# A change to a kernel

A Trainium2 kernel in raw Bass. Each change is traced through the code before it is run; then its result is given, and at the end why.

## The inputs

The reference program's inputs, by name, type and shape:

~~~text
L0_attn_x: float32 [16, 256, 128]
L0_attn_Wq: float32 [128, 128]
L0_attn_bq: float32 [128]
L0_attn_Wk: float32 [128, 128]
L0_attn_bk: float32 [128]
L0_attn_Wv: float32 [128, 128]
L0_attn_bv: float32 [128]
L0_attn_Wo: float32 [128, 128]
L0_attn_bo: float32 [128]
L0_attn_nrope_freq: float32 [1]
L0_ffn_W: float32 [128, 128]
L0_ffn_Wp: float32 [32, 128]
L0_ffn_bp: float32 [32]
L0_ffn_sim: float32 [32, 4]
L0_ffn_temp: float32 [1]
L0_ffn_Wd0: float32 [1, 128]
L0_ffn_Wu0: float32 [128, 1]
L0_ffn_Wd1: float32 [2, 128]
L0_ffn_Wu1: float32 [128, 2]
L0_ffn_Wd2: float32 [4, 128]
L0_ffn_Wu2: float32 [128, 4]
L0_ffn_Wd3: float32 [8, 128]
L0_ffn_Wu3: float32 [128, 8]
~~~

## The kernel

This version passes the check below. Parts that the changes do not touch are left out, as marked.

~~~python
import math
import numpy as np
import concourse.bass as bass
from concourse import mybir
from concourse.alu_op_type import AluOpType as ALU
from contextlib import ExitStack
F32 = mybir.dt.float32
BF16 = mybir.dt.bfloat16
F32R = mybir.dt.float32r
ACT = mybir.ActivationFunctionType
AX = mybir.AxisListType
B, T, E = 16, 256, 128
P = 128
HEADS, HD = 2, 64
ROT = 16
TILES = T // P
PAIRS = B // 2
PT = 2 * TILES
UNITS = 4
VW = E + 1
VT = HEADS * VW
STEPS = PAIRS + 4
RANKS = [1, 2, 4, 8]
EXPERTS = len(RANKS)
RANK = sum(RANKS)
FIRST = [sum(RANKS[:e]) for e in range(EXPERTS)]
PROJ = 32
RW = PROJ + 2 * RANK
ZW = RW + E
BANK = 512
ROWS = 4 * E + PROJ + 2
AT_BV, AT_BO, AT_BP, AT_TEMP, AT_FREQ = 2 * E, 3 * E, 4 * E, 4 * E + PROJ, 4 * E + PROJ + 1
QK_SCALE = HD ** -0.5
EPS = 1e-5
CLAMP_MAX = float(np.log(1.0 / 0.01))
BASE_SPAN, BASE_LOW = 3400.0, 8300.0
ANGLE_STEP = 2.0 * math.pi / (T - 1)
def layer(nc, x, w_attn, vectors, w_ffn, w_down, sim, out):
    x_d = x.rearrange("b (p j) d -> p b (j d)", j=TILES)
    out_d = out.rearrange("b (p j) d -> p b (j d)", j=TILES)
    ctx = ExitStack()
    with ctx:
        def sb(name, shape, dt=F32):
            return ctx.enter_context(nc.sbuf_tensor(name, shape, dt))
        def bank(name):
            return ctx.enter_context(nc.psum_tensor(name, [P, BANK], F32))
        def sem(name):
            return ctx.enter_context(nc.semaphore(name))
        ident, ident_r = sb("ident", [P, P]), sb("ident_r", [P, P], F32R)
        centre = sb("centre", [P, P])
        ones = sb("ones", [PROJ, PROJ])
        power, root = sb("power", [P, PT]), sb("root", [P, PT])
        eps, one, tiny = sb("eps", [P, PT]), sb("one", [P, PT]), sb("tiny", [P, PT])
        code, share = sb("code", [P, RANK]), sb("share", [P, RANK])
        w_raw, vec = sb("w_raw", [P, 4 * E]), sb("vec", [P, ROWS])
        w_qk, wo_c, turned = sb("w_qk", [P, 2 * E]), sb("wo_c", [P, E]), sb("turned", [P, 2 * P])
        w_up, w_low = sb("w_up", [P, 4 * E], F32R), sb("w_low", [P, 4 * E], F32R)
        bias_y, mean_w = sb("bias_y", [P, E]), sb("mean_w", [P, 4])
        ffn_raw, down_raw = sb("ffn_raw", [P, E + RANK]), sb("down_raw", [PROJ + RANK, E])
        w_mix, w_z = sb("w_mix", [P, ZW]), sb("w_z", [P, ZW])
        wu_raw = sb("wu_raw", [P, PT, 2, 16])
        wu_up, wu_low = sb("wu_up", [P, PT, E], F32R), sb("wu_low", [P, PT, E], F32R)
        sim_raw, sim_sq = sb("sim_raw", [PROJ, EXPERTS]), sb("sim_sq", [PROJ, EXPERTS])
        sim_n, sim_r, heat = sb("sim_n", [PROJ, EXPERTS]), sb("sim_r", [PROJ, RANK]), sb("heat", [PROJ, 2])
        bp_t, bias_b = sb("bp_t", [PROJ, P]), sb("bias_b", [P, RW])
        freq_c, pos, expo, inv_freq = sb("freq_c", [P, 4]), sb("pos", [P, TILES]), sb("expo", [P, ROT]), sb("inv_freq", [P, ROT])
        angle, waves = sb("angle", [P, 4, TILES, ROT]), sb("waves", [P, 2, TILES, ROT])
        cos_x, sin_x = sb("cos_x", [P, TILES, 4, 2, ROT]), sb("sin_x", [P, TILES, 4, 2, ROT])
        x_all, y_all = sb("x_all", [P, B * T]), sb("y_all", [P, PAIRS * PT, VW])
        v_all = sb("v_all", [P, B * TILES * VT])
        stats1, tmp1 = sb("stats1", [P, PT, 6]), sb("tmp1", [P, 3, PT])
        ve1, mean1, rs1, nm1 = sb("ve1", [P, 2, PT]), sb("mean1", [P, 2, PT]), sb("rs1", [P, 2, PT]), sb("nm1", [P, 2, PT])
        xn, xn_up, xn_low = sb("xn", [P, PT, E]), sb("xn_up", [P, PT, P], F32R), sb("xn_low", [P, PT, P], F32R)
        qk, turn, qk_t = sb("qk", [P, PT, 4, HD]), sb("turn", [P, 2, TILES * 4, 2, ROT]), sb("qk_t", [P, 2, 2, T])
        neg_max = sb("neg_max", [P, UNITS, TILES])
        probs, probs_t = sb("probs", [P, UNITS, TILES, T]), sb("probs_t", [P, UNITS, TILES, T])
        den = sb("den", [P, UNITS, TILES])
        sq_y, var_y, rsy = sb("sq_y", [P, PT, VW]), sb("var_y", [P, PT]), sb("rsy", [P, PT])
        stats2, tmp2, ve2 = sb("stats2", [P, PT, 6]), sb("tmp2", [P, 3, PT]), sb("ve2", [P, PT])
        std2, least2, eps2 = sb("std2", [P, PT]), sb("least2", [P, PT]), sb("eps2", [P, PT])
        x2_t, bias_s, route = sb("x2_t", [P, PT, P]), sb("bias_s", [P, PT, RW]), sb("route", [P, PT, RW])
        proj_sq, norm2, inv_norm = sb("proj_sq", [P, PT, PROJ]), sb("norm2", [P, PT]), sb("inv_norm", [P, PT])
        top, below, logit, expl = sb("top", [P, PT]), sb("below", [P, PT, RANK]), sb("logit", [P, PT, RANK]), sb("expl", [P, PT, RANK])
        total, key, key_top = sb("total", [P, PT]), sb("key", [P, PT, RANK]), sb("key_top", [P, PT])
        picked, gate = sb("picked", [P, PT, RANK]), sb("gate", [P, PT, RANK])
        gated, gated_t = sb("gated", [P, PT, 2, 16], F32R), sb("gated_t", [P, P], F32R)
        sq_z, var_z, rsz = sb("sq_z", [P, PT, E]), sb("var_z", [P, PT]), sb("rsz", [P, PT])
        ps_s0 = bank("ps_s0")
        ps_s1 = bank("ps_s1")
        ps_a = bank("ps_a")
        ps_b = bank("ps_b")
        ps_c = bank("ps_c")
        ps_d = bank("ps_d")
        ps_z0, ps_z1 = bank("ps_z0"), bank("ps_z1")
        ps_s = (ps_s0, ps_s1)
        unit_bank = (ps_a, ps_b, ps_c, ps_a)
        qkv_bank = (ps_b, ps_d, ps_c, ps_d)
        qkt_bank = (ps_s1, ps_c)
        ps_z = [z[:, 0:2 * ZW].rearrange("p (t c) -> p t c", t=2) for z in (ps_z0, ps_z1)]
        x_loaded, stored = sem("x_loaded"), sem("stored")
        vec_loaded, attn_loaded, ffn_loaded = sem("vec_loaded"), sem("attn_loaded"), sem("ffn_loaded")
        pool_consts, dve_consts = sem("pool_consts"), sem("dve_consts")
        fold_mm, turned_out, fold_link, w_up_ready, front_ready = (
            sem("fold_mm"), sem("turned_out"), sem("fold_link"), sem("w_up_ready"), sem("front_ready"))
# ... lines 105 to 107 left out
        heat_in, heat_ready, sim_norm = sem("heat_in"), sem("heat_ready"), sem("sim_norm")
        post_mm, post_dve, post_link = sem("post_mm"), sem("post_dve"), sem("post_link")
        link1, var1, pool1, rstd1 = sem("link1"), sem("var1"), sem("pool1"), sem("rstd1")
        xn_ready, xt_done, xt_out, xt_low = sem("xn_ready"), sem("xt_done"), sem("xt_out"), sem("xt_low")
# ... lines 112 to 119 left out
        squared, norm_ready, inv_norm_ready = sem("squared"), sem("norm_ready"), sem("inv_norm_ready")
        route_link, logits_ready, exps_ready, gated_ready = (
            sem("route_link"), sem("logits_ready"), sem("exps_ready"), sem("gated_ready"))
        dt_done, dt_out, z_done, varz, eps_z, rstdz = (
            sem("dt_done"), sem("dt_out"), sem("z_done"), sem("varz"), sem("eps_z"), sem("rstdz"))
        out_ready = sem("out_ready")
        def has(n):
            return 0 <= n < PAIRS
        def rows(n, t):
            return slice(n * PT * E + t * E, n * PT * E + (t + 1) * E)
        PASSES = range(-1, PAIRS + 2)
        block = ctx.enter_context(nc.Block())
# ... lines 132 to 148 left out
        def _(pool):
            pool.memset(ident[:, :], 0.0).then_inc(pool_consts, 1)
            pool.iota(pos[:, :], pattern=[[1, TILES]], base=0, channel_multiplier=TILES,
                      allow_small_or_imprecise_dtypes=True).then_inc(rope_link, 1)
            pool.iota(expo[:, :], pattern=[[1, ROT]], base=0, channel_multiplier=0,
                      allow_small_or_imprecise_dtypes=True).then_inc(rope_link, 1)
            pool.wait_ge(pool_consts, 1)
            pool.affine_select(out=ident[:, :], in_=ident[:, :], compare_op=ALU.not_equal, fill=1.0,
                               base=0, pattern=[[-1, P]], channel_multiplier=1).then_inc(pool_consts, 1)
            pool.memset(one[:, :], 1.0)
            pool.memset(eps[:, :], EPS)
            pool.memset(tiny[:, :], 1e-24)
            pool.memset(root[:, :], 0.5)
            pool.memset(power[:, :], -0.5).then_inc(pool_consts, 1)
            pool.memset(v_all[:, :].rearrange("p (t c) -> p t c", c=VW)[:, :, E:VW], 1.0)
            pool.memset(y_all[:, :, E:VW], (EPS * E) ** 0.5).then_inc(pool_consts, 1)
            pool.memset(wu_raw[:, :, :, :], 0.0)
            pool.memset(gated[:, :, :, :].bitcast(F32), 0.0)
            pool.memset(wu_up[:, :, :].bitcast(F32), 0.0)
            pool.memset(wu_low[:, :, :].bitcast(F32), 0.0).then_inc(pool_consts, 1)
            pool.wait_ge(pool_consts, 5)
            pool.tensor_copy(ident_r[:, :], ident[:, :]).then_inc(pool_consts, 1)
            def norm_rows(n):
                k = n % 2
                pool.wait_ge(var1, n + 1)
                pool.tensor_tensor(rs1[:, k, :], ve1[:, k, :], power[:, :], ALU.pow).then_inc(pool1, 1)
            def norm_shift(n):
                k = n % 2
                pool.wait_ge(pool1, 2 * n + 1)
                pool.tensor_tensor(nm1[:, k, :], mean1[:, k, :], rs1[:, k, :], ALU.mult).then_inc(pool1, 1)
                pool.wait_ge(pool1, 2 * n + 2)
                pool.tensor_tensor(nm1[:, k, :], nm1[:, k, :], one[:, :], ALU.add).then_inc(rstd1, 1)
            def rope(n, b):
                if n == 0 and b == 0:
# ... lines 183 to 195 left out
            def inverse_lengths(n):
                pool.wait_ge(norm_ready, n + 1)
                pool.tensor_tensor(inv_norm[:, :], norm2[:, :], power[:, :], ALU.pow).then_inc(inv_norm_ready, 1)
            def factors_y(n):
                pool.wait_ge(vary, 2 * n + 2)
                pool.tensor_tensor(rsy[:, :], var_y[:, :], power[:, :], ALU.pow).then_inc(rstdy, 1)
            def factors_z(n):
                pool.wait_ge(varz, n + 1)
                pool.tensor_tensor(var_z[:, :], var_z[:, :], eps2[:, :], ALU.add).then_inc(eps_z, 1)
                pool.wait_ge(eps_z, n + 1)
                pool.tensor_tensor(rsz[:, :], var_z[:, :], power[:, :], ALU.pow).then_inc(rstdz, 1)
            def deviation(n):
                pool.wait_ge(var2, n + 1)
                pool.tensor_tensor(std2[:, :], ve2[:, :], root[:, :], ALU.pow).then_inc(std_ready, 1)
            def scaled_guards(n):
                pool.tensor_tensor(eps2[:, :], ve2[:, :], eps[:, :], ALU.mult)
                pool.tensor_tensor(least2[:, :], ve2[:, :], tiny[:, :], ALU.mult).then_inc(least_ready, 1)
            norm_rows(0)
            norm_shift(0)
            pool.wait_ge(rope_link, 6)
            pool.tensor_tensor(inv_freq[:, :], freq_c[:, 3:4].to_broadcast([P, ROT]), expo[:, :], ALU.pow).then_inc(inv_ready, 1)
            for a in PASSES:
                if has(a - 2):
                    inverse_lengths(a - 2)
                if has(a - 1):
# ... lines 221 to 227 left out
                if a == 0:
                    pool.wait_ge(post_link, 2)
                    pool.tensor_tensor(sim_n[:, :], sim_sq[:, :], power[0:PROJ, 0:EXPERTS], ALU.pow).then_inc(sim_norm, 1)
                if has(a - 2):
# ... lines 232 to 239 left out
        def _(act):
            act.dma_start(vec[:, :], vectors.partition_broadcast(P)).then_inc(vec_loaded, 16)
            act.dma_start(ffn_raw[:, :], w_ffn).then_inc(ffn_loaded, 16)
            act.dma_start(down_raw[:, :], w_down).then_inc(ffn_loaded, 16)
            act.dma_start(sim_raw[:, :], sim).then_inc(ffn_loaded, 16)
            act.wait_ge(vec_loaded, 16)
            act.activation(freq_c[:, 1:2], vec[:, AT_FREQ:AT_FREQ + 1], ACT.Exp, scale=-1.0).then_inc(rope_link, 1)
            def turned_weights():
                act.wait_ge(fold_mm, 1)
                act.activation(turned[:, :], ps_z0[:, 0:2 * P], ACT.Copy).then_inc(turned_out, 1)
            def normalise_first():
                act.wait_ge(rstd1, 1)
                for t in range(PT):
                    act.activation(xn[:, t, :], x_all[:, rows(0, t)], ACT.Identity,
                                   bias=nm1[:, 0, t:t + 1], scale=rs1[:, 0, t:t + 1]).then_inc(xn_ready, 1)
            def normalise(n):
                for t in (2, 3):
                    act.activation(xn[:, t, :], x_all[:, rows(n, t)], ACT.Identity,
                                   bias=nm1[:, n % 2, t:t + 1], scale=rs1[:, n % 2, t:t + 1]).then_inc(xn_ready, 1)
            def rows_up(n):
                act.wait_ge(xt_done, n + 1)
                act.activation(xn_up[:, :, :].rearrange("p t c -> p (t c)"), ps_b[:, :], ACT.Copy).then_inc(xt_out, 1)
            def qk_copy(n, t):
                act.wait_ge(qkv_done, n * 4 + t + 1)
                act.activation(qk[:, t, :, :].rearrange("p g c -> p (g c)"), qkv_bank[t][:, 0:2 * E], ACT.Copy).then_inc(qk_out, 1)
            def v_copy(n, t):
                if n == 0 and t == 0:
                    act.wait_ge(pool_consts, 4)
                at = (n * PT + t) * VT
                act.activation(v_all[:, at:at + VT].rearrange("p (h c) -> p h c", h=HEADS)[:, :, 0:E],
                               qkv_bank[t][:, 2 * E:4 * E].rearrange("p (h c) -> p h c", h=HEADS), ACT.Copy).then_inc(v_out, 1)
            def qkt_copy(n, b):
                act.wait_ge(qkt_done, n * 2 + b + 1)
                act.activation(qk_t[:, b, :, :], qkt_bank[b][:, :].rearrange("p (a t) -> p a t", a=2), ACT.Copy).then_inc(qkt_out, 1)
            def exps(n, u):
                act.wait_ge(max_ready, n * 4 + u + 1)
                for j in range(TILES):
                    last = act.activation(probs[:, u, j, :], ps_s[u % 2][:, j * T:(j + 1) * T], ACT.Exp,
                                          bias=neg_max[:, u, j:j + 1])
                last.then_inc(probs_ready, 1)
            def probs_copy(n, u):
                act.wait_ge(pt_done, n * 4 + u + 1)
                act.activation(probs_t[:, u, :, :], unit_bank[u][:, :].rearrange("p (a t) -> p a t", a=TILES), ACT.Copy).then_inc(pt_out, 1)
            def variance_y(n, b):
                act.wait_ge(y_ready, n * 4 + 2 * b + 2)
                for t in (2 * b, 2 * b + 1):
                    last = act.activation(sq_y[:, t, :], y_all[:, n * PT + t, :], ACT.Square, scale=E ** -0.5,
                                          accum_out=var_y[:, t:t + 1])
                last.then_inc(vary, 1)
            def x2_copy(n):
                act.wait_ge(x2t_done, n + 1)
                act.activation(x2_t[:, :, :].rearrange("p t c -> p (t c)"), ps_s0[:, :], ACT.Copy).then_inc(x2t_out, 1)
            def squares(n):
                act.wait_ge(route_ready, 2 * n + 2)
                act.activation(proj_sq[:, :, :], route[:, :, 0:PROJ], ACT.Square).then_inc(squared, 1)
            def expert_exps(n):
                act.wait_ge(logits_ready, n + 1)
                act.activation(expl[:, :, :], logit[:, :, :], ACT.Exp).then_inc(exps_ready, 1)
            def gated_copy(n):
                act.wait_ge(dt_done, n + 1)
                act.activation(gated_t[:, :], ps_d[:, 0:P], ACT.Copy).then_inc(dt_out, 1)
            def variance_z(n):
                for t in range(PT):
                    act.wait_ge(z_done, n * 2 + t // 2 + 1)
                    last = act.activation(sq_z[:, t, :], ps_z[t // 2][:, t % 2, RW:ZW], ACT.Square, scale=E ** -0.5,
                                          accum_out=var_z[:, t:t + 1])
                last.then_inc(varz, 1)
# ... lines 307 to 366 left out
        def _(dve):
# ... lines 368 to 372 left out
            last.then_inc(dve_consts, 1)
            dve.wait_ge(pool_consts, 2)
            dve.tensor_scalar(centre[:, :], ident[:, :], -1.0 / E, None, ALU.add).then_inc(dve_consts, 1)
            links = {}
            def link(ins, chain, least=0):
                links[chain] = max(links.get(chain, 0), least) + 1
                ins.then_inc(chain, 1)
                dve.wait_ge(chain, links[chain])
            def stats(n, t):
                if t == 0:
                    dve.wait_ge(x_loaded, (n + 1) * 16)
                ins = dve.bn_stats(stats1[:, t, :], x_all[:, rows(n, t)])
                if t == PT - 1:
                    ins.then_inc(link1, 1)
            def gap(n):
                dve.wait_ge(link1, n * 3 + 1)
                dve.tensor_tensor(tmp1[:, 0, :], stats1[:, :, 1], stats1[:, :, 4], ALU.subtract).then_inc(link1, 1)
                dve.scalar_tensor_tensor(tmp1[:, 1, :], stats1[:, :, 2], EPS * E, stats1[:, :, 5], ALU.add, ALU.add)
            def mean(n):
                dve.wait_ge(link1, n * 3 + 2)
                dve.scalar_tensor_tensor(mean1[:, n % 2, :], tmp1[:, 0, :], -0.5, stats1[:, :, 4], ALU.mult, ALU.subtract)
                dve.scalar_tensor_tensor(tmp1[:, 2, :], tmp1[:, 0, :], 0.25, tmp1[:, 0, :], ALU.mult, ALU.mult).then_inc(link1, 1)
            def variance(n):
                dve.wait_ge(link1, n * 3 + 3)
                dve.scalar_tensor_tensor(ve1[:, n % 2, :], tmp1[:, 1, :], 1.0 / E, tmp1[:, 2, :], ALU.mult, ALU.add).then_inc(var1, 1)
            def normalise(n, half):
                if half == 0:
                    dve.wait_ge(rstd1, n + 1)
                for t in (2 * half, 2 * half + 1):
                    dve.tensor_scalar(xn[:, t, :], x_all[:, rows(n, t)], rs1[:, n % 2, t:t + 1], nm1[:, n % 2, t:t + 1],
                                      ALU.mult, ALU.add).then_inc(xn_ready, 1)
            def rows_low(n):
                dve.wait_ge(xt_out, n + 1)
                dve.tensor_tensor(xn_low[:, :, :].rearrange("p t c -> p (t c)"), ps_b[:, :],
                                  xn_up[:, :, :].rearrange("p t c -> p (t c)").bitcast(F32), ALU.subtract).then_inc(xt_low, 1)
            def row_max(n, u):
                dve.wait_ge(scores_done, n * 4 + u + 1)
                dve.tensor_reduce(neg_max[:, u, :], ps_s[u % 2][:, :].rearrange("p (j k) -> p j k", j=TILES),
                                  AX.X, ALU.max, negate=True).then_inc(max_ready, 1)
            def weights_sum(n, u):
                dve.wait_ge(pv_done, n * 4 + u + 1)
                dve.reciprocal(den[:, u, :], unit_bank[u][:, 0:TILES * VW].rearrange("p (j c) -> p j c", j=TILES)[:, :, E]).then_inc(den_ready, 1)
            def add_head(n, u, j):
                b, h = u // 2, u % 2
                if n == 0 and u == 0 and j == 0:
                    dve.wait_ge(pool_consts, 4)
                dve.wait_ge(den_ready, n * 4 + u + 1)
                y = y_all[:, n * PT + 2 * b + j, 0:E]
                ins = dve.scalar_tensor_tensor(y, unit_bank[u][:, j * VW:j * VW + E], den[:, u, j:j + 1],
                                               bias_y[:, :] if h == 0 else y, ALU.mult, ALU.add)
                if j == TILES - 1:
                    ins.then_inc(y_ready, 1)
            def residual_y(n, t):
                dve.wait_ge(rstdy, n + 1)
                dve.scalar_tensor_tensor(x_all[:, rows(n, t)], y_all[:, n * PT + t, 0:E], rsy[:, t:t + 1],
                                         x_all[:, rows(n, t)], ALU.mult, ALU.add).then_inc(x2_ready, 1)
            def stats_2(n, t):
                dve.wait_ge(x2_ready, n * 4 + t + 1)
                ins = dve.bn_stats(stats2[:, t, :], x_all[:, rows(n, t)])
                if t == PT - 1:
                    ins.then_inc(link2, 1)
            def gap_2(n):
                dve.wait_ge(link2, n * 3 + 1)
                dve.tensor_tensor(tmp2[:, 0, :], stats2[:, :, 1], stats2[:, :, 4], ALU.subtract).then_inc(link2, 1)
            def square_2(n):
                dve.wait_ge(link2, n * 3 + 2)
                dve.scalar_tensor_tensor(tmp2[:, 1, :], stats2[:, :, 2], EPS * E, stats2[:, :, 5], ALU.add, ALU.add)
                dve.scalar_tensor_tensor(tmp2[:, 2, :], tmp2[:, 0, :], 0.25, tmp2[:, 0, :], ALU.mult, ALU.mult).then_inc(link2, 1)
            def variance_2(n):
                dve.wait_ge(link2, n * 3 + 3)
                dve.scalar_tensor_tensor(ve2[:, :], tmp2[:, 1, :], 1.0 / E, tmp2[:, 2, :], ALU.mult, ALU.add).then_inc(var2, 1)
            def scaled_bias(n):
                dve.wait_ge(std_ready, n + 1)
                dve.tensor_tensor(bias_s[:, :, :], bias_b[:, :].unsqueeze(1).to_broadcast([P, PT, RW]),
                                  std2[:, :].unsqueeze(2).to_broadcast([P, PT, RW]), ALU.mult).then_inc(scaled, 1)
            def add_bias(n, k):
                dve.wait_ge(scaled, n + 1)
                dve.wait_ge(r_done, n * 2 + k + 1)
                dve.tensor_tensor(route[:, 2 * k:2 * k + 2, :], ps_z[k][:, :, 0:RW],
                                  bias_s[:, 2 * k:2 * k + 2, :], ALU.add).then_inc(route_ready, 1)
            def rank_wide(row):
                return row[:, :].unsqueeze(2).to_broadcast([P, PT, RANK])
            def top_logit(n):
                dve.wait_ge(route_ready, n * 2 + 2)
                dve.tensor_reduce(top[:, :], route[:, :, PROJ + RANK:RW], AX.X, ALU.max).then_inc(route_link, 1)
            def square_sum(n):
                dve.wait_ge(squared, n + 1)
                dve.tensor_reduce(norm2[:, :], proj_sq[:, :, :], AX.X, ALU.add).then_inc(route_link, 1)
            def length(n):
                dve.wait_ge(least_ready, n + 1)
                dve.wait_ge(route_link, n * 10 + 2)
                dve.tensor_tensor(norm2[:, :], norm2[:, :], least2[:, :], ALU.max).then_inc(norm_ready, 1)
            def below_top(n):
                dve.wait_ge(route_link, n * 10 + 1)
                dve.tensor_tensor(below[:, :, :], route[:, :, PROJ + RANK:RW], rank_wide(top), ALU.subtract).then_inc(route_link, 1)
            def keys(n):
                dve.wait_ge(route_link, n * 10 + 3)
                dve.scalar_tensor_tensor(key[:, :, :], below[:, :, :], 0.0,
                                         code[:, :].unsqueeze(1).to_broadcast([P, PT, RANK]), ALU.is_ge, ALU.mult).then_inc(route_link, 1)
            def top_key(n):
                dve.wait_ge(route_link, n * 10 + 4)
                dve.tensor_reduce(key_top[:, :], key[:, :, :], AX.X, ALU.max).then_inc(route_link, 1)
            def logits(n):
                dve.wait_ge(inv_norm_ready, n + 1)
                dve.tensor_tensor(logit[:, :, :], below[:, :, :], rank_wide(inv_norm), ALU.mult).then_inc(logits_ready, 1)
            def is_top(n):
                dve.wait_ge(route_link, n * 10 + 5)
                dve.tensor_tensor(key[:, :, :], key[:, :, :], rank_wide(key_top), ALU.is_equal).then_inc(route_link, 1)
            def shares(n):
                dve.wait_ge(exps_ready, n + 1)
                dve.tensor_tensor(expl[:, :, :], expl[:, :, :], share[:, :].unsqueeze(1).to_broadcast([P, PT, RANK]), ALU.mult).then_inc(route_link, 1)
            def pick(n):
                dve.wait_ge(route_link, n * 10 + 6)
                dve.tensor_tensor(picked[:, :, :], key[:, :, :], route[:, :, PROJ:PROJ + RANK], ALU.mult)
            def sum_exps(n):
                dve.wait_ge(route_link, n * 10 + 7)
                dve.tensor_reduce(total[:, :], expl[:, :, :], AX.X, ALU.add).then_inc(route_link, 1)
            def invert_sum(n):
                dve.wait_ge(route_link, n * 10 + 8)
                dve.reciprocal(total[:, :], total[:, :]).then_inc(route_link, 1)
            def gates(n):
                dve.wait_ge(route_link, n * 10 + 9)
                dve.tensor_tensor(gate[:, :, :], picked[:, :, :], rank_wide(total), ALU.mult).then_inc(route_link, 1)
            def gates_up(n):
                dve.wait_ge(route_link, n * 10 + 10)
                dve.tensor_copy(gated[:, :, 0, 0:RANK], gate[:, :, :]).then_inc(gated_ready, 1)
            def gates_low(n):
                dve.wait_ge(gated_ready, n * 2 + 1)
                dve.tensor_tensor(gated[:, :, 1, 0:RANK], gate[:, :, :], gated[:, :, 0, 0:RANK].bitcast(F32),
                                  ALU.subtract).then_inc(gated_ready, 1)
            def residual_z(n, t):
                if t == 0:
                    dve.wait_ge(rstdz, n + 1)
                dve.scalar_tensor_tensor(x_all[:, rows(n, t)], ps_z[t // 2][:, t % 2, RW:ZW], rsz[:, t:t + 1],
                                         x_all[:, rows(n, t)], ALU.mult, ALU.add).then_inc(out_ready, 1)
            def later_weights(part):
                if part == 0:
                    dve.wait_ge(ffn_loaded, 48)
                    dve.wait_ge(pool_consts, 6)
                    link(dve.tensor_tensor(sim_sq[:, :], sim_raw[:, :], sim_raw[:, :], ALU.mult), post_link)
                    dve.tensor_copy(wu_raw[:, :, :, 0:RANK].rearrange("p t h c -> p (t h) c"),
                                    ffn_raw[:, E:E + RANK].unsqueeze(1).to_broadcast([P, 2 * PT, RANK])).then_inc(post_dve, 1)
                elif part == 1:
                    dve.wait_ge(post_mm, 1)
                    link(dve.tensor_scalar(sim_sq[:, :], ps_z1[0:PROJ, P:P + EXPERTS], 1e-24, None, ALU.max), post_link)
                    dve.tensor_copy(bp_t[:, :], ps_z1[0:PROJ, 0:P])
                    dve.tensor_copy(w_mix[:, RW:ZW], ps_z0[:, 0:E])
                    dve.tensor_copy(w_mix[:, 0:PROJ + RANK], ps_z0[:, E:E + PROJ + RANK]).then_inc(post_dve, 1)
                elif part == 2:
                    dve.wait_ge(post_mm, 2)
                    for t in range(PT):
                        rr = slice(32 * t, 32 * t + 32)
                        last = dve.tensor_copy(wu_up[rr, t, :], ps_z0[rr, 0:E])
                    link(last, post_link)
                    for t in range(PT):
                        rr = slice(32 * t, 32 * t + 32)
                        last = dve.tensor_tensor(wu_low[rr, t, :], ps_z0[rr, 0:E], wu_up[rr, t, :].bitcast(F32), ALU.subtract)
                    last.then_inc(post_dve, 1)
                elif part == 3:
                    dve.wait_ge(sim_norm, 1)
                    dve.wait_ge(heat_ready, 1)
                    link(dve.tensor_tensor(sim_n[:, :], sim_raw[:, :], sim_n[:, :], ALU.mult), post_link)
                    for x_, r in enumerate(RANKS):
                        last = dve.tensor_scalar(sim_r[:, FIRST[x_]:FIRST[x_] + r], sim_n[:, x_:x_ + 1].to_broadcast([PROJ, r]),
                                                 heat[:, 0:1], None, ALU.mult)
                    last.then_inc(post_dve, 1)
                elif part == 4:
                    dve.wait_ge(post_mm, 3)
                    dve.tensor_copy(bias_b[:, PROJ + RANK:RW], ps_z1[:, RANK:2 * RANK])
                    dve.tensor_copy(bias_b[:, 0:PROJ], vec[:, AT_BP:AT_BP + PROJ])
                    dve.tensor_copy(w_mix[:, PROJ + RANK:RW], ps_z1[:, 0:RANK]).then_inc(post_dve, 1)
                else:
                    dve.wait_ge(post_mm, 4)
                    dve.tensor_copy(w_z[:, :], ps_z0[:, 0:ZW]).then_inc(post_dve, 1)
            for t in range(PT):
                stats(0, t)
# ... lines 549 to 552 left out
            links[rope_link] = 3
            link(dve.tensor_scalar(freq_c[:, 2:3], freq_c[:, 1:2], 1.0, None, ALU.add), rope_link)
            link(dve.reciprocal(freq_c[:, 2:3], freq_c[:, 2:3]), rope_link)
            dve.tensor_scalar(expo[:, :], expo[:, :], -1.0 / ROT, None, ALU.mult)
            link(dve.tensor_scalar(freq_c[:, 3:4], freq_c[:, 2:3], BASE_SPAN, BASE_LOW, ALU.mult, ALU.add), rope_link)
            dve.wait_ge(attn_loaded, 16)
            link(dve.tensor_reduce(mean_w[:, 0:1], w_raw[:, 3 * E:4 * E], AX.X, ALU.add), fold_link)
            link(dve.tensor_scalar(mean_w[:, 0:1], mean_w[:, 0:1], 1.0 / E, None, ALU.mult), fold_link)
            link(dve.tensor_scalar(wo_c[:, :], w_raw[:, 3 * E:4 * E], mean_w[:, 0:1], None, ALU.subtract), fold_link)
            dve.wait_ge(fold_mm, 2)
            link(dve.scalar_tensor_tensor(w_qk[:, :], vec[:, 0:2 * E], 1.0 / E, ps_a[:, 0:2 * E], ALU.mult, ALU.add), fold_link)
            dve.tensor_scalar(w_up[:, 0:E], w_qk[:, 0:E], QK_SCALE, None, ALU.mult)
            dve.tensor_copy(w_up[:, E:2 * E], w_qk[:, E:2 * E]).then_inc(w_up_ready, 1)
            dve.wait_ge(w_up_ready, 1)
            dve.scalar_tensor_tensor(w_low[:, 0:E], w_qk[:, 0:E], QK_SCALE, w_up[:, 0:E].bitcast(F32), ALU.mult, ALU.subtract)
            dve.tensor_tensor(w_low[:, E:2 * E], w_qk[:, E:2 * E], w_up[:, E:2 * E].bitcast(F32), ALU.subtract)
            dve.wait_ge(fold_mm, 3)
            folded = ((slice(2 * E, 3 * E), ps_z1[:, 0:E]), (slice(3 * E, 4 * E), ps_z0[:, 0:E]))
            for cols, src in folded:
                last = dve.tensor_copy(w_up[:, cols], src)
            last.then_inc(w_up_ready, 1)
            dve.wait_ge(w_up_ready, 2)
            for cols, src in folded:
                last = dve.tensor_tensor(w_low[:, cols], src, w_up[:, cols].bitcast(F32), ALU.subtract)
            last.then_inc(front_ready, 1)
            rows_low(0)
# ... lines 579 to 604 left out
            for a in PASSES:
# ... lines 606 to 608 left out
                if nxt and a >= 0:
                    rows_low(a + 1)
                if done:
                    top_logit(a - 2)
                    square_sum(a - 2)
                if now:
                    row_max(a, 0)
                if done:
                    length(a - 2)
                if last_:
                    weights_sum(a - 1, 3)
                if done:
                    below_top(a - 2)
                if last_:
# ... lines 623 to 628 left out
                if a == 1:
                    later_weights(5)
                if done:
                    keys(a - 2)
                if has(a + 3):
                    stats(a + 3, 0)
                if done:
                    top_key(a - 2)
                    logits(a - 2)
                    is_top(a - 2)
                if has(a + 3):
                    stats(a + 3, 1)
                    stats(a + 3, 2)
                if done:
                    shares(a - 2)
                    pick(a - 2)
                if has(a + 3):
                    stats(a + 3, 3)
                if done:
                    sum_exps(a - 2)
                if last_:
                    residual_y(a - 1, 0)
                if done:
                    invert_sum(a - 2)
                if has(a + 3):
                    gap(a + 3)
                if done:
                    gates(a - 2)
                if has(a + 3):
                    mean(a + 3)
                if done:
                    gates_up(a - 2)
                if has(a + 3):
                    variance(a + 3)
                if done:
                    gates_low(a - 2)
                if now:
                    row_max(a, 2)
                if last_:
                    residual_y(a - 1, 1)
                    residual_y(a - 1, 2)
                if now:
                    row_max(a, 3)
                    weights_sum(a, 0)
                if a == 0:
                    later_weights(2)
                if last_:
                    stats_2(a - 1, 0)
# ... lines 677 to 698 left out
                if far:
                    normalise(a + 2, 0)
                if done:
                    residual_z(a - 2, 0)
                    residual_z(a - 2, 1)
                    residual_z(a - 2, 2)
                if done:
                    residual_z(a - 2, 3)
                if now:
# ... lines 708 to 723 left out
        def _(pe):
            def turn_x(n):
                pe.wait_ge(xn_ready, 4 * n + 4)
                if n >= 2:
                    pe.wait_ge(y_ready, 4 * (n - 2) + 2)
                elif n == 1:
                    pe.wait_ge(v_out, 1)
                for t in range(PT):
                    last = pe.transpose(ps_b[:, t * P:(t + 1) * P], xn[:, t, :], ident[:, :])
                last.then_inc(xt_done, 1)
            def project_qkv(n, t, bank_free):
                pe.wait_ge(xt_low, n + 1)
                pe.wait_ge(*bank_free)
                q = qkv_bank[t]
                pe.matmul(q[:, :], xn_low[:, t, :], w_up[:, :], start=True, stop=False)
                pe.matmul(q[:, :], xn_up[:, t, :], w_low[:, :], start=False, stop=False)
                pe.matmul(q[:, :], xn_up[:, t, :], w_up[:, :], start=False, stop=True).then_inc(qkv_done, 1)
            def turn_qk(n, b, bank_free):
                pe.wait_ge(rope_done, n * 2 + b + 1)
                pe.wait_ge(*bank_free)
                for a_ in range(2):
                    for j in range(TILES):
                        last = pe.transpose(qkt_bank[b][:, a_ * T + j * P:a_ * T + (j + 1) * P],
                                            qk[:, 2 * b + j, 2 * a_:2 * a_ + 2, :].rearrange("p g c -> p (g c)"), ident[:, :])
                last.then_inc(qkt_done, 1)
            def scores(n, b, bank_free):
                pe.wait_ge(qkt_out, n * 2 + b + 1)
                pe.wait_ge(*bank_free)
                for j in range(TILES):
                    for h in range(HEADS):
                        r = slice(h * HD, (h + 1) * HD)
                        last = pe.matmul(ps_s[h][:, j * T:(j + 1) * T], qk_t[r, b, 0, j * P:(j + 1) * P],
                                         qk_t[r, b, 1, :], start=True, stop=True)
                        if j == TILES - 1:
                            last.then_inc(scores_done, 1)
            def turn_probs(n, u, bank_free):
                pe.wait_ge(probs_ready, n * 4 + u + 1)
                pe.wait_ge(*bank_free)
                for i in range(TILES):
                    for j in range(TILES):
                        last = pe.transpose(unit_bank[u][:, i * T + j * P:i * T + (j + 1) * P],
                                            probs[:, u, j, i * P:(i + 1) * P], ident[:, :])
                last.then_inc(pt_done, 1)
            def weigh(n, u):
                b, h = u // 2, u % 2
                pe.wait_ge(pt_out, n * 4 + u + 1)
                for j in range(TILES):
                    for i in range(TILES):
                        at = (n * PT + 2 * b + i) * VT + h * VW
                        last = pe.matmul(unit_bank[u][:, j * VW:(j + 1) * VW], probs_t[:, u, i, j * P:(j + 1) * P],
                                         v_all[:, at:at + VW], start=(i == 0), stop=(i == TILES - 1))
                last.then_inc(pv_done, 1)
            def turn_x2(n):
                pe.wait_ge(x2_ready, 4 * n + 4)
                if has(n + 1):
                    pe.wait_ge(probs_ready, 4 * (n + 1) + 3)
                else:
                    pe.wait_ge(x2t_out, n)
                for t in range(PT):
                    last = pe.transpose(ps_s0[:, t * P:(t + 1) * P], x_all[:, rows(n, t)], ident[:, :])
                last.then_inc(x2t_done, 1)
            def project_z(n, k):
                if n == 0:
                    pe.wait_ge(post_dve, 6)
                else:
                    pe.wait_ge(out_ready, 4 * (n - 1) + 2 * k + 2)
                pe.wait_ge(x2t_out, n + 1)
                for t in range(2):
                    last = pe.matmul(ps_z[k][:, t, :], x2_t[:, 2 * k + t, :], w_z[:, :], start=(t == 0), stop=False,
                                     skip_group_check=True)
                last.then_inc(r_done, 1)
            def turn_gated(n, bank_free):
                pe.wait_ge(gated_ready, 2 * n + 2)
                pe.wait_ge(*bank_free)
                pe.transpose(ps_d[:, 0:P].bitcast(F32R), gated[:, :, :, :].rearrange("p t h c -> p (t h c)"),
                             ident_r[:, :]).then_inc(dt_done, 1)
            def low_rank(n):
                pe.wait_ge(dt_out, n + 1)
                for k in range(2):
                    for wu in (wu_up, wu_low):
                        last = pe.matmul(ps_z[k][:, :, RW:ZW], gated_t[:, :], wu[:, 2 * k:2 * k + 2, :],
                                         start=False, stop=True, skip_group_check=True)
                    last.then_inc(z_done, 1)
            def later_weights(part):
                if part == 0:
                    pe.wait_ge(post_link, 1)
                    pe.wait_ge(front_ready, 1)
                    pe.matmul(ps_z1[0:PROJ, P:P + EXPERTS], ones[:, :], sim_sq[:, :], start=True, stop=True)
                    pe.transpose(ps_z1[0:PROJ, 0:P], vec[:, AT_BP:AT_BP + PROJ], ident[:, :])
                    pe.matmul(ps_z0[:, 0:E], ffn_raw[:, 0:E], centre[:, :], start=True, stop=True)
                    pe.transpose(ps_z0[:, E:E + PROJ + RANK], down_raw[:, :],
                                 ident[0:PROJ + RANK, 0:PROJ + RANK]).then_inc(post_mm, 1)
                elif part == 1:
                    pe.wait_ge(post_dve, 2)
                    pe.matmul(ps_z0[:, 0:E], wu_raw[:, :, :, :].rearrange("p t h c -> p (t h c)"), centre[:, :],
                              start=True, stop=True).then_inc(post_mm, 1)
                elif part == 2:
                    pe.wait_ge(post_dve, 4)
                    pe.matmul(ps_z1[:, 0:RANK], down_raw[0:PROJ, :], sim_r[:, :], start=True, stop=True)
                    pe.matmul(ps_z1[:, RANK:2 * RANK], bp_t[:, :], sim_r[:, :], start=True, stop=True).then_inc(post_mm, 1)
                else:
                    pe.wait_ge(post_dve, 5)
                    pe.matmul(ps_z0[:, 0:ZW], centre[:, :], w_mix[:, :], start=True, stop=True).then_inc(post_mm, 1)
            pe.wait_ge(dve_consts, 2)
            pe.wait_ge(attn_loaded, 16)
            pe.matmul(ps_z0[:, 0:P], w_raw[:, 2 * E:3 * E], centre[:, :], start=True, stop=True)
            pe.wait_ge(vec_loaded, 16)
            pe.transpose(ps_z0[:, P:2 * P], vec[:, AT_BV:AT_BV + E], ident[:, :]).then_inc(fold_mm, 1)
            pe.matmul(ps_a[:, 0:2 * E], centre[:, :], w_raw[:, 0:2 * E], start=True, stop=True).then_inc(fold_mm, 1)
            pe.wait_ge(turned_out, 1)
            pe.wait_ge(fold_link, 3)
            pe.matmul(ps_z1[:, 0:E], turned[0:HD, 0:P], wo_c[0:HD, :], start=True, stop=True)
            pe.matmul(ps_z0[:, 0:E], turned[HD:2 * HD, 0:P], wo_c[HD:2 * HD, :], start=True, stop=True)
            pe.matmul(ps_s0[:, 0:E], turned[:, P:2 * P], wo_c[:, :], start=True, stop=True).then_inc(fold_mm, 1)
            turn_x(0)
            pe.wait_ge(front_ready, 1)
            for a in PASSES:
                now, nxt, last_, done = has(a), has(a + 1), has(a - 1), has(a - 2)
                if now:
                    turn_qk(a, 1, (y_ready, 4 * (a - 1) + 3) if last_ else (v_out, 3))
# ... lines 844 to 855 left out
                if a == 0:
                    later_weights(1)
                if done:
                    turn_gated(a - 2, (v_out, 4 * (a + 1) + 2) if nxt else (v_out, 4 * PAIRS) if now else (dt_out, a - 2))
                if now:
                    weigh(a, 0)
                if done:
                    low_rank(a - 2)
                if now:
# ... lines 865 to 891 left out
def kernel(**inputs):
    import concourse.bacc as bacc
    from concourse.bass_utils import run_bass_kernel_spmd
    def attn(n):
        return np.asarray(inputs["L0_attn_" + n])
    def ffn(n):
        return np.asarray(inputs["L0_ffn_" + n])
# ... lines 899 to 907 left out
    args = [nc.dram_tensor(name, a.shape, mybir.dt.from_np(a.dtype), kind="ExternalInput").ap() for name, a in arrays.items()]
    out = nc.dram_tensor("out", (B, T, E), F32, kind="ExternalOutput").ap()
# ... lines 910 to 913 left out
~~~

## The check

Each version is built for the chip and then run in the instruction-level simulator with its race detector on. The run must end, and the outputs must be finite and agree with the reference within bounds. A version can fail by a data race, a semaphore race, a deadlock, NaN or inf, wrong values, a read of memory that it has not written, or a refusal by the build. The simulator fills memory that was never written with NaN and refuses most reads of bytes that still belong to an earlier tile.

## Change 1, to the kernel above

~~~diff
--- before.py
+++ after.py
@@ -25,6 +25,7 @@
 RANK = sum(RANKS)
 FIRST = [sum(RANKS[:e]) for e in range(EXPERTS)]
 PROJ = 32
+LANE = P // PT
 RW = PROJ + 2 * RANK
 ZW = RW + E
 BANK = 512
@@ -46,7 +47,7 @@
             return ctx.enter_context(nc.psum_tensor(name, [P, BANK], F32))
         def sem(name):
             return ctx.enter_context(nc.semaphore(name))
-        ident, ident_r = sb("ident", [P, P]), sb("ident_r", [P, P], F32R)
+        ident = sb("ident", [P, P])
         centre = sb("centre", [P, P])
         ones = sb("ones", [PROJ, PROJ])
         power, root = sb("power", [P, PT]), sb("root", [P, PT])
@@ -58,8 +59,7 @@
         bias_y, mean_w = sb("bias_y", [P, E]), sb("mean_w", [P, 4])
         ffn_raw, down_raw = sb("ffn_raw", [P, E + RANK]), sb("down_raw", [PROJ + RANK, E])
         w_mix, w_z = sb("w_mix", [P, ZW]), sb("w_z", [P, ZW])
-        wu_raw = sb("wu_raw", [P, PT, 2, 16])
-        wu_up, wu_low = sb("wu_up", [P, PT, E], F32R), sb("wu_low", [P, PT, E], F32R)
+        wu_raw, wu_z = sb("wu_raw", [P, PT, LANE]), sb("wu_z", [P, PT, E])
         sim_raw, sim_sq = sb("sim_raw", [PROJ, EXPERTS]), sb("sim_sq", [PROJ, EXPERTS])
         sim_n, sim_r, heat = sb("sim_n", [PROJ, EXPERTS]), sb("sim_r", [PROJ, RANK]), sb("heat", [PROJ, 2])
         bp_t, bias_b = sb("bp_t", [PROJ, P]), sb("bias_b", [P, RW])
@@ -82,8 +82,8 @@
         proj_sq, norm2, inv_norm = sb("proj_sq", [P, PT, PROJ]), sb("norm2", [P, PT]), sb("inv_norm", [P, PT])
         top, below, logit, expl = sb("top", [P, PT]), sb("below", [P, PT, RANK]), sb("logit", [P, PT, RANK]), sb("expl", [P, PT, RANK])
         total, key, key_top = sb("total", [P, PT]), sb("key", [P, PT, RANK]), sb("key_top", [P, PT])
-        picked, gate = sb("picked", [P, PT, RANK]), sb("gate", [P, PT, RANK])
-        gated, gated_t = sb("gated", [P, PT, 2, 16], F32R), sb("gated_t", [P, P], F32R)
+        picked = sb("picked", [P, PT, RANK])
+        gated, gated_t = sb("gated", [P, PT, LANE]), sb("gated_t", [P, P])
         sq_z, var_z, rsz = sb("sq_z", [P, PT, E]), sb("var_z", [P, PT]), sb("rsz", [P, PT])
         ps_s0 = bank("ps_s0")
         ps_s1 = bank("ps_s1")
@@ -162,12 +162,9 @@
             pool.memset(power[:, :], -0.5).then_inc(pool_consts, 1)
             pool.memset(v_all[:, :].rearrange("p (t c) -> p t c", c=VW)[:, :, E:VW], 1.0)
             pool.memset(y_all[:, :, E:VW], (EPS * E) ** 0.5).then_inc(pool_consts, 1)
-            pool.memset(wu_raw[:, :, :, :], 0.0)
-            pool.memset(gated[:, :, :, :].bitcast(F32), 0.0)
-            pool.memset(wu_up[:, :, :].bitcast(F32), 0.0)
-            pool.memset(wu_low[:, :, :].bitcast(F32), 0.0).then_inc(pool_consts, 1)
-            pool.wait_ge(pool_consts, 5)
-            pool.tensor_copy(ident_r[:, :], ident[:, :]).then_inc(pool_consts, 1)
+            pool.memset(wu_raw[:, :, :], 0.0)
+            pool.memset(gated[:, :, :], 0.0)
+            pool.memset(wu_z[:, :, :], 0.0).then_inc(pool_consts, 1)
             def norm_rows(n):
                 k = n % 2
                 pool.wait_ge(var1, n + 1)
@@ -460,46 +457,39 @@
                 dve.tensor_reduce(norm2[:, :], proj_sq[:, :, :], AX.X, ALU.add).then_inc(route_link, 1)
             def length(n):
                 dve.wait_ge(least_ready, n + 1)
-                dve.wait_ge(route_link, n * 10 + 2)
+                dve.wait_ge(route_link, n * 9 + 2)
                 dve.tensor_tensor(norm2[:, :], norm2[:, :], least2[:, :], ALU.max).then_inc(norm_ready, 1)
             def below_top(n):
-                dve.wait_ge(route_link, n * 10 + 1)
+                dve.wait_ge(route_link, n * 9 + 1)
                 dve.tensor_tensor(below[:, :, :], route[:, :, PROJ + RANK:RW], rank_wide(top), ALU.subtract).then_inc(route_link, 1)
             def keys(n):
-                dve.wait_ge(route_link, n * 10 + 3)
+                dve.wait_ge(route_link, n * 9 + 3)
                 dve.scalar_tensor_tensor(key[:, :, :], below[:, :, :], 0.0,
                                          code[:, :].unsqueeze(1).to_broadcast([P, PT, RANK]), ALU.is_ge, ALU.mult).then_inc(route_link, 1)
             def top_key(n):
-                dve.wait_ge(route_link, n * 10 + 4)
+                dve.wait_ge(route_link, n * 9 + 4)
                 dve.tensor_reduce(key_top[:, :], key[:, :, :], AX.X, ALU.max).then_inc(route_link, 1)
             def logits(n):
                 dve.wait_ge(inv_norm_ready, n + 1)
                 dve.tensor_tensor(logit[:, :, :], below[:, :, :], rank_wide(inv_norm), ALU.mult).then_inc(logits_ready, 1)
             def is_top(n):
-                dve.wait_ge(route_link, n * 10 + 5)
+                dve.wait_ge(route_link, n * 9 + 5)
                 dve.tensor_tensor(key[:, :, :], key[:, :, :], rank_wide(key_top), ALU.is_equal).then_inc(route_link, 1)
             def shares(n):
                 dve.wait_ge(exps_ready, n + 1)
                 dve.tensor_tensor(expl[:, :, :], expl[:, :, :], share[:, :].unsqueeze(1).to_broadcast([P, PT, RANK]), ALU.mult).then_inc(route_link, 1)
             def pick(n):
-                dve.wait_ge(route_link, n * 10 + 6)
+                dve.wait_ge(route_link, n * 9 + 6)
                 dve.tensor_tensor(picked[:, :, :], key[:, :, :], route[:, :, PROJ:PROJ + RANK], ALU.mult)
             def sum_exps(n):
-                dve.wait_ge(route_link, n * 10 + 7)
+                dve.wait_ge(route_link, n * 9 + 7)
                 dve.tensor_reduce(total[:, :], expl[:, :, :], AX.X, ALU.add).then_inc(route_link, 1)
             def invert_sum(n):
-                dve.wait_ge(route_link, n * 10 + 8)
+                dve.wait_ge(route_link, n * 9 + 8)
                 dve.reciprocal(total[:, :], total[:, :]).then_inc(route_link, 1)
             def gates(n):
-                dve.wait_ge(route_link, n * 10 + 9)
-                dve.tensor_tensor(gate[:, :, :], picked[:, :, :], rank_wide(total), ALU.mult).then_inc(route_link, 1)
-            def gates_up(n):
-                dve.wait_ge(route_link, n * 10 + 10)
-                dve.tensor_copy(gated[:, :, 0, 0:RANK], gate[:, :, :]).then_inc(gated_ready, 1)
-            def gates_low(n):
-                dve.wait_ge(gated_ready, n * 2 + 1)
-                dve.tensor_tensor(gated[:, :, 1, 0:RANK], gate[:, :, :], gated[:, :, 0, 0:RANK].bitcast(F32),
-                                  ALU.subtract).then_inc(gated_ready, 1)
+                dve.wait_ge(route_link, n * 9 + 9)
+                dve.tensor_tensor(gated[:, :, 0:RANK], picked[:, :, :], rank_wide(total), ALU.mult).then_inc(gated_ready, 1)
             def residual_z(n, t):
                 if t == 0:
                     dve.wait_ge(rstdz, n + 1)
@@ -508,10 +498,10 @@
             def later_weights(part):
                 if part == 0:
                     dve.wait_ge(ffn_loaded, 48)
-                    dve.wait_ge(pool_consts, 6)
+                    dve.wait_ge(pool_consts, 5)
                     link(dve.tensor_tensor(sim_sq[:, :], sim_raw[:, :], sim_raw[:, :], ALU.mult), post_link)
-                    dve.tensor_copy(wu_raw[:, :, :, 0:RANK].rearrange("p t h c -> p (t h) c"),
-                                    ffn_raw[:, E:E + RANK].unsqueeze(1).to_broadcast([P, 2 * PT, RANK])).then_inc(post_dve, 1)
+                    dve.tensor_copy(wu_raw[:, :, 0:RANK],
+                                    ffn_raw[:, E:E + RANK].unsqueeze(1).to_broadcast([P, PT, RANK])).then_inc(post_dve, 1)
                 elif part == 1:
                     dve.wait_ge(post_mm, 1)
                     link(dve.tensor_scalar(sim_sq[:, :], ps_z1[0:PROJ, P:P + EXPERTS], 1e-24, None, ALU.max), post_link)
@@ -521,12 +511,8 @@
                 elif part == 2:
                     dve.wait_ge(post_mm, 2)
                     for t in range(PT):
-                        rr = slice(32 * t, 32 * t + 32)
-                        last = dve.tensor_copy(wu_up[rr, t, :], ps_z0[rr, 0:E])
-                    link(last, post_link)
-                    for t in range(PT):
-                        rr = slice(32 * t, 32 * t + 32)
-                        last = dve.tensor_tensor(wu_low[rr, t, :], ps_z0[rr, 0:E], wu_up[rr, t, :].bitcast(F32), ALU.subtract)
+                        rr = slice(LANE * t, LANE * (t + 1))
+                        last = dve.tensor_copy(wu_z[rr, t, :], ps_z0[rr, 0:E])
                     last.then_inc(post_dve, 1)
                 elif part == 3:
                     dve.wait_ge(sim_norm, 1)
@@ -656,12 +642,7 @@
                     gates(a - 2)
                 if has(a + 3):
                     mean(a + 3)
-                if done:
-                    gates_up(a - 2)
-                if has(a + 3):
                     variance(a + 3)
-                if done:
-                    gates_low(a - 2)
                 if now:
                     row_max(a, 2)
                 if last_:
@@ -793,17 +774,15 @@
                                      skip_group_check=True)
                 last.then_inc(r_done, 1)
             def turn_gated(n, bank_free):
-                pe.wait_ge(gated_ready, 2 * n + 2)
+                pe.wait_ge(gated_ready, n + 1)
                 pe.wait_ge(*bank_free)
-                pe.transpose(ps_d[:, 0:P].bitcast(F32R), gated[:, :, :, :].rearrange("p t h c -> p (t h c)"),
-                             ident_r[:, :]).then_inc(dt_done, 1)
+                pe.transpose(ps_d[:, 0:P], gated[:, :, :].rearrange("p t c -> p (t c)"), ident[:, :]).then_inc(dt_done, 1)
             def low_rank(n):
                 pe.wait_ge(dt_out, n + 1)
                 for k in range(2):
-                    for wu in (wu_up, wu_low):
-                        last = pe.matmul(ps_z[k][:, :, RW:ZW], gated_t[:, :], wu[:, 2 * k:2 * k + 2, :],
-                                         start=False, stop=True, skip_group_check=True)
-                    last.then_inc(z_done, 1)
+                    r = slice(2 * k * LANE, 2 * (k + 1) * LANE)
+                    pe.matmul(ps_z[k][:, :, RW:ZW], gated_t[r, :], wu_z[r, 2 * k:2 * k + 2, :],
+                              start=False, stop=True, skip_group_check=True).then_inc(z_done, 1)
             def later_weights(part):
                 if part == 0:
                     pe.wait_ge(post_link, 1)
@@ -815,7 +794,7 @@
                                  ident[0:PROJ + RANK, 0:PROJ + RANK]).then_inc(post_mm, 1)
                 elif part == 1:
                     pe.wait_ge(post_dve, 2)
-                    pe.matmul(ps_z0[:, 0:E], wu_raw[:, :, :, :].rearrange("p t h c -> p (t h c)"), centre[:, :],
+                    pe.matmul(ps_z0[:, 0:E], wu_raw[:, :, :].rearrange("p t c -> p (t c)"), centre[:, :],
                               start=True, stop=True).then_inc(post_mm, 1)
                 elif part == 2:
                     pe.wait_ge(post_dve, 4)
~~~

### Trace

1. The diff in order.
 - Adds `LANE = 128 // 4 = 32`.
 - Drops `ident_r`, `wu_up`, `wu_low` and `gate`. `wu_raw` and `gated` become fp32 [128, 4, 32], `gated_t` becomes fp32, and `wu_z` [128, 4, 128] is new.
 - Pool: fewer memsets. `pool.wait_ge(pool_consts, 5)` and the `ident_r` copy go, so `pool_consts` ends at 5.
 - DVE: the `route_link` stride goes from 10 to 9. `gates` writes `gated` and increments `gated_ready`; `gates_up` and `gates_low` go.
 - `later_weights`: part 0 waits 5, and part 2 makes one set of copies with no link.
 - PE: `turn_gated` waits n + 1. `low_rank` does one K = 64 matmul per bank. The weight matmul reads the new `wu_raw` shape.

2. `route_link` recounted. The increments are top_logit 1, square_sum 2, below_top 3, keys 4, top_key 5, is_top 6, shares 7, sum_exps 8, invert_sum 9. The waits are length 2, below_top 1, keys 3, top_key 4, is_top 5, pick 6, sum_exps 7, invert_sum 8, gates 9. For n = 0 the total is 9. For n = 3, top_logit brings it to 28 and `below_top` waits 28. For n = 7 the last wait is 72 and the total is 72. `pick` has no increment, but sum_exps and invert_sum follow it on the same in-order queue, and `gates` waits for invert_sum's increment, as before. The count closes.

3. `gated_ready`: one increment per n, and PE waits n + 1, so n = 0 needs 1 and n = 7 needs 8. Could `gates(n)` overwrite `gated` while PE still transposes n-1? The transpose gives `dt_done`, ACT gives `dt_out`, `low_rank` gives `z_done`, ACT gives `varz`, Pool gives `rstdz`, and DVE's `residual_z(n-1, 0)` waits `rstdz` one pass before `gates(n)`. Ordered.

4. Layout. `wu_raw` flattened has columns 32t + c, filled for c < 15 and zero for the rest. The matmul with `centre` therefore puts row c of the centred weight at output row 32t + c. `wu_z[rr, t, :]` takes rows 32t to 32t+31, and its other blocks stay zero from the memset. `gated` flattened gives the same rows after the transpose, and its columns 15 to 31 are zero. For k = 0, r = 0:64 meets blocks t = 0, 1. For k = 1, r = 64:128 meets t = 2, 3. Products across tokens meet zeros. Values are right, with fp32 replacing the split pair.

5. Legality of `low_rank`. `gated_t[r, :]` is [64, 128], `wu_z[r, 2k:2k+2, :]` is 256 moving columns, and both start at partition 0 or 64. `ps_z[k][:, :, RW:ZW]` spans columns 62..189 and 252..379 of one bank. Do the two row tiles share a bank? k = 0 writes `ps_z0` and k = 1 writes `ps_z1`, so no. The earlier full-height `project_z` into the same bank is separated by r_done, route_ready, gated_ready, dt_done and dt_out. The `has_written` bits of all 380 columns were set by `project_z` (start only at t = 0), so start=False accumulates. `z_done` still rises twice per n.

6. `turn_gated`: `gated`, `ident` and `ps_d` are all fp32. PE has `ident` through `dve_consts` 2, which follows DVE's wait for `pool_consts` 2. Closed.

7. `later_weights`. Part 0 waits `pool_consts` 5, which is the increment on the `wu_z` memset. The `wu_raw` and `gated` memsets precede it on Pool, the same arrangement as before. Part 2: PE waits `post_dve` 2, DVE waits `post_mm` 2, and one `post_dve` increment remains, so `project_z`'s 6 stands. The lost `post_link` increment only shifts `links`, which is computed. The printed absolute waits on it are 1 and 2, both before part 2.

8. The wait removed from Pool. Which later Pool reads did `pool.wait_ge(pool_consts, 5)` cover besides `ident`? The increments are ident memset 1, affine_select 2, `power` memset 3, `y_all` memset 4, last memset 5. Waiting for 5 therefore also waited for `power`, `one`, `eps`, `tiny` and `root`. The next Pool compute is `norm_rows(0)`: `pool.wait_ge(var1, n + 1)`, then `pool.tensor_tensor(rs1..., ve1..., power[:, :], ALU.pow)`. It reads `power`, which Pool wrote six instructions earlier.

9. Does `var1` carry that order indirectly? `var1` comes from DVE `variance(0)`. DVE's only printed Pool wait before it is `dve.wait_ge(pool_consts, 2)`, met by affine_select, which precedes the `power` memset. `stats` waits `x_loaded`, a load, and `link1` is DVE's own. Lines 368 to 372 and 549 to 552 of DVE are left out; no printed line supplies a wait for 3. The remaining Pool waits before this read are only `pool_consts` 1.

10. Does Pool's queue order make the read safe? The Trainium skill's GPSIMD page says that completion does not hold back the next Pool instruction, and that a hazard arises when another core wrote the partitions. Here each core reads its own 16 partitions of `power`, so that silicon case does not directly apply. The check is a race detector, though. The printed code puts an own-engine wait before several other dependent Pool reads: `pool.wait_ge(pool_consts, 1)` stands before affine_select even with two iotas between, and `norm_shift` waits `pool1`, `factors_z` waits `eps_z`. DVE does the same with `link1`, `link2` and `route_link`. Before the change the `power` read had such a wait, and now it has none.

11. The other constants: `one` is read in `norm_shift(0)` after `pool1` 2, an increment by Pool instructions issued after the memset, so it is covered once in-order completion is granted. `eps`, `tiny` and `root` are read later, behind such waits too. The bare access is `power` in `norm_rows(0)`.

12. Weighing. Arithmetic, counts, banks and liveness close. The one open place is the `power` memset against `norm_rows(0)`: no printed semaphore orders write and read once the wait for 5 is gone. It is met very early and on every schedule if the detector asks for completion order within Pool. The doubt is whether it does, and what the omitted DVE lines wait for. The forecast is a data race on `power`, held with moderate confidence.

Verdict before the run: it fails with a data race (chance of passing: 42 in 100).

### Result

The version failed with a data race.

~~~text
RaceCondition: Single-core race (core 0)
READ(power) without proper synchronization with prior op WRITE(power) which is Pool instruction #14, but this READ is only synchronized with Pool instructions through #9.
Prior Instruction I-100 :  PL Memset out=[dt.float32@power_set:[[4, 128], [1, 4]]] mode=Const constant=3204448256  update:S[pool_consts]++1
Current Instruction I-107 :  PL TensorTensor wait:S[var1]>=1 out=[dt.float32@rs1_set:[[8, 128], [1, 4]]] in=[dt.float32@ve1_set:[[8, 128], [1, 4]], dt.float32@power_set:[[4, 128], [1, 4]]] op=AluOpType.pow  update:S[pool1]++1
~~~

## Trying a fix

Steps 8 to 10 found it. I-100 is the `power` memset, Pool instruction #14, the third increment of `pool_consts`; I-107 is `norm_rows(0)`, ordered only through #9. The deleted `pool.wait_ge(pool_consts, 5)` supplied that order, so the wait returns without the `ident_r` copy.

~~~diff
--- before.py
+++ after.py
@@ -166,4 +166,5 @@
             pool.memset(gated[:, :, :], 0.0)
             pool.memset(wu_z[:, :, :], 0.0).then_inc(pool_consts, 1)
+            pool.wait_ge(pool_consts, 5)
             def norm_rows(n):
                 k = n % 2
~~~

The wait counts all five increments, each issued earlier on Pool, so it cannot deadlock and leaves no uncounted increment. It orders the memsets of `power`, `one`, `eps`, `tiny` and `root` before their Pool reads. No count changes. The remaining risk is a second fault that this early stop hid, in the `route_link` stride of 9 or the 64-row matmuls of `low_rank`; both recount cleanly in the printed lines. Chance of passing: 90 in 100.

The patched version passed the check.

The run confirms that the restored wait removes the race on `power` and that no second fault was hidden in the simulator; the patched version was not run on a chip. The patch cures the fault and keeps the whole change except the removed wait. The `power` read needs only the third increment, so waiting for 5 orders more than the reported fault requires, as the original kernel did. No other printed place needs mending.

## Why change 1 failed

The deciding rule comes from the message: queue order on Pool does not count as synchronization. Before the change, the wait placed for the `ident_r` copy also ordered every earlier constant before everything later on Pool. A total of 5 is a real completion wait, since it needs all five increments.

The GPSIMD page of the Trainium skill limits its hazard to partitions that a different core wrote in the preceding instruction. Both operands here are [128, 4] from the same start partition, so each core reads what it wrote. That hazard does not reach this read, so the restored wait mends what the checker objects to; neither version was run on a chip.

The trace in hindsight. The forecast was right, by the real cause. Steps 8 and 9 decided it, and both hold. Recounted: `power` is increment 3, six instructions before the read; `route_link` ends at 72; the bank columns are 62..189 and 252..379.

Step 9 rested partly on left-out DVE lines. "only synchronized with Pool instructions through #9" settles that they add no later Pool wait in time. Step 10 inferred from the code's own-engine waits that the detector wants them within Pool; the message confirms it. The patched version supports steps 2 to 7 in the simulator. Step 11's cover for `one` was never tested alone, because the repair orders it as well.

To carry over. When a change deletes a semaphore wait, alone or with the instruction after it, list every earlier access which that wait also ordered. For each later conflicting compute access, on that engine or on an engine that waits for its later increments, find another wait or an explicit drain that reaches the earlier access (pairs of TensorE matmuls or transposes apart, unless they write one bank and quadrant from different row tiles of one tiling mode), following indirect chains to the last increment they carry.
